# A change to a kernel

A Trainium2 kernel in raw Bass. Each change is traced through the code before it is run; then its result is given, and at the end why.

## The inputs

From the reference program:

~~~python
kernel_name = 'mk_adaln_attn_ffn_d1_seqx_r8_685fd6'
~~~

The reference program's inputs, by name, type and shape:

~~~text
x: float32 [128, 32, 256]
cond_2048: float32 [128, 256]
L0_cond_W_ih: float32 [256, 768]
L0_cond_W_hh: float32 [256, 768]
L0_cond_b_ih: float32 [768]
L0_cond_b_hh: float32 [768]
L0_attn_Wq: float32 [256, 256]
L0_attn_bq: float32 [256]
L0_attn_Wk: float32 [256, 256]
L0_attn_bk: float32 [256]
L0_attn_Wv: float32 [256, 256]
L0_attn_bv: float32 [256]
L0_attn_Wo: float32 [256, 256]
L0_attn_bo: float32 [256]
L0_cond2_coupling: float32 [256, 256]
L0_cond2_bias: float32 [256]
L0_ffn_w_gate: float32 [832, 256]
L0_ffn_w_up: float32 [832, 256]
L0_ffn_w_down: float32 [256, 832]
~~~

## The kernel

This version passes the check below.

~~~python
from contextlib import ExitStack
import concourse.bass as bass
from concourse import mybir
F32 = mybir.dt.float32
BF16 = mybir.dt.bfloat16
ALU = mybir.AluOpType
ACT = mybir.ActivationFunctionType
X = mybir.AxisListType.X
T = 32
B = 128
NI = 832
NK = 7
DT = 0.01
EPSILON = 0.08
ALPHA = 0.7
BETA = 0.8
CLAMP = 20.0
MAGIC = 12582912.0
TINY = 1e-5
class Engine:
    def __init__(self, name, sem):
        self.name, self.sem, self.count, self.todo, self.seen = name, sem, 0, [], {}
    def __call__(self, make, *waits, inc=True):
        need = []
        for w in waits:
            if w is not None and self.seen.get(id(w[0]), 0) < w[1]:
                self.seen[id(w[0])] = w[1]
                need.append(w)
        if inc:
            self.count += 1
        self.todo.append((make, need, inc))
        return (self.sem, self.count)
    def run(self, eng):
        for make, need, inc in self.todo:
            for sem, value in need:
                eng.wait_ge(sem, value)
            ins = make(eng)
            if inc:
                ins.then_inc(self.sem, 1)
def build(nc, xT, condT, wih, whh, bih, bhh, wq, wk, wv, wo, bqkvo, coupT, cbias, wgT, wuT, wdT, out):
    h = DT
    c = h / 2
    K1 = EPSILON * c
    A = K1 * BETA
    SH = ALPHA / BETA
    with ExitStack() as ctx:
        def sb(name, shape, dt=F32):
            return ctx.enter_context(nc.sbuf_tensor(name, shape, dt))
        def sem(name):
            return ctx.enter_context(nc.semaphore(name))
        PS = ctx.enter_context(nc.psum_tensor("PS", [128, 8, 512], F32))
        x_s = sb("x_s", [128, 2, T * B])
        h_s = sb("h_s", [128, 2, T * B])
        q_s = sb("q_s", [128, 2, T * B])
        k_s = sb("k_s", [128, 2, T * B])
        x1n = k_s[:, :, :].rearrange("p c n -> p (c n)").rearrange("p (t d) -> p t d", d=256)
        cond = sb("cond", [128, 2, B])
        wrk = sb("wrk", [128, 4864])
        coup = sb("coup", [128, 2, 256])
        wo_s = sb("wo_s", [128, 2, 256])
        wqkv = sb("wqkv", [128, 3, 2, 256])
        bi = sb("bi", [128, 6])
        bh = sb("bh", [128, 6])
        bg = sb("bg", [128, 6])
        ba = sb("ba", [128, 4, 2])
        cb = sb("cb", [128, 2])
        ident = sb("ident", [128, 128])
        identb = sb("identb", [128, 128], BF16)
        ones = sb("ones", [128, 128])
        wg_q = sb("wg_q", [128, 2, NI], BF16)
        wu_q = sb("wu_q", [128, 2, NI], BF16)
        wd_q = sb("wd_q", [128, NK, 256], BF16)
        wsum = sb("wsum", [128, 4])
        wmean = sb("wmean", [128, 4])
        wscale = sb("wscale", [128, 4])
        wdeq = sb("wdeq", [128, 4])
        big = sb("big", [128, 9216])
        s_pe, s_act, s_dve, s_pool = sem("s_pe"), sem("s_act"), sem("s_dve"), sem("s_pool")
        PE, AC, DV, PO = (Engine("tensor", s_pe), Engine("scalar", s_act),
                          Engine("vector", s_dve), Engine("gpsimd", s_pool))
        SP = Engine("sync", None)
        dma_sems = []
        def load(dst, src, *waits):
            s = sem(f"ld{len(dma_sems)}")
            dma_sems.append(s)
            SP(lambda e: e.dma_start(dst, src).then_inc(s, 16), *waits, inc=False)
            return (s, 16)
        kp = lambda d: d.rearrange("(k p) n -> p k n", p=128)
        xv = xT.rearrange("(k p) t b -> p k t b", p=128)
        whh_s = wrk[:, 0:1536].rearrange("p (k n) -> p k n", k=2)
        wih_s = wrk[:, 1536:3072].rearrange("p (k n) -> p k n", k=2)
        l_wih = load(wih_s, kp(wih))
        l_x = []
        def load_x(n):
            dst = x_s[:, :, n * 512:(n + 1) * 512].rearrange("p k (t b) -> p k t b", b=B)
            l_x.append([load(dst[:, k], xv[:, k, 4 * n:4 * n + 4, :]) for k in range(2)])
        load_x(0)
        l_bi, l_bh = load(bi[:, :], bih), load(bh[:, :], bhh)
        l_whh = load(whh_s, kp(whh))
        l_cond = load(cond[:, :, :], kp(condT))
        l_ba = load(ba[:, :, :], bqkvo)
        l_wqkv = [load(wqkv[:, i], kp(w)) for i, w in enumerate((wq, wk, wv))]
        load_x(1)
        wstage = wrk[:, 3072:3072 + 2 * NI]
        l_wg = load(wstage.rearrange("p (k n) -> p k n", k=2), kp(wgT))
        for n in range(2, 8):
            load_x(n)
        l_wo = load(wo_s[:, :, :], kp(wo))
        l_coup = load(coup[:, :, :], kp(coupT))
        l_cb = load(cb[:, :], cbias)
        t_o = PO(lambda e: e.memset(ones[:, :], 1.0))
        t_i = PO(lambda e: e.memset(ident[:, :], 0.0))
        t_id = PO(lambda e: e.affine_select(out=ident[:, :], in_=ident[:, :], compare_op=ALU.not_equal, fill=1.0,
                                            base=0, pattern=[[-1, 128]], channel_multiplier=1), t_i)
        t_idb = PO(lambda e: e.tensor_copy(identb[:, :], ident[:, :]), t_id)
        t_bg = DV(lambda e: e.tensor_tensor(bg[:, 0:4], bi[:, 0:4], bh[:, 0:4], ALU.add), l_bi, l_bh)
        t_bg = DV(lambda e: e.tensor_copy(bg[:, 4:6], bi[:, 4:6]), l_bi)
        def quantise(i, src, dst, loaded, size):
            t = DV(lambda e: e.tensor_reduce(wsum[:, i:i + 1], src, X, ALU.add, apply_absolute_value=True), loaded)
            t = PE(lambda e: e.matmul(PS[:, 7, i:i + 1], ones[:, :], wsum[:, i:i + 1], start=True, stop=True), t, t_o)
            t = DV(lambda e: e.tensor_scalar(wmean[:, i:i + 1], PS[:, 7, i:i + 1], 1.0 / size, TINY,
                                             ALU.mult, ALU.max), t)
            t_m = t
            t = DV(lambda e: e.reciprocal(wscale[:, i:i + 1], wmean[:, i:i + 1]), t)
            DV(lambda e: e.tensor_scalar(wdeq[:, i:i + 1], wmean[:, i:i + 1], 1.0 / 127.0, None, ALU.mult), t_m)
            t2 = DV(lambda e: e.tensor_scalar(dst, src, wscale[:, i:i + 1], 0.5, ALU.mult, ALU.is_gt), t)
            t1 = DV(lambda e: e.tensor_scalar(src, src, wscale[:, i:i + 1], -0.5, ALU.mult, ALU.is_lt), t2)
            return DV(lambda e: e.tensor_tensor(dst, dst, src, ALU.subtract), t1)
        gi = big[:, 0:6144].rearrange("p (r m n) -> p r m n", r=2, m=6)
        g_ar, g_r, g_u, g_v, g_n, g_az, g_z, g_o, g_zh, g_a, g_h0, g_h1 = (
            big[:, 6144 + 256 * i:6144 + 256 * (i + 1)] for i in range(12))
        bulk_free = [None] * 4
        bulk_n = [0]
        def bulk(weight, moving, evacuate, *waits):
            slot = bulk_n[0] % 4
            bulk_n[0] += 1
            bank = 3 + slot
            for k in range(2):
                t = PE(lambda e, k=k: e.matmul(PS[:, bank, :], weight(k), moving(k), start=k == 0, stop=k == 1),
                       bulk_free[slot], *waits, inc=k == 1)
            def later():
                bulk_free[slot] = evacuate(PS[:, bank, :], t)
                return bulk_free[slot]
            return later
        t_gi = {}
        gi_read = [None, None]
        def gi_unit(n, m):
            later = bulk(lambda k: wih_s[:, k, m * 128:(m + 1) * 128], lambda k: x_s[:, k, n * 512:(n + 1) * 512],
                           lambda p, t: AC(lambda e: e.activation(gi[:, n % 2, m, :], p, ACT.Identity,
                                                                  bias=bg[:, m:m + 1]), t, t_bg, gi_read[n % 2]),
                           l_wih, *l_x[n])
            def evac():
                t_gi[n] = later()
            return evac
        t_h = {}
        def qk_unit(n, i):
            w, m = divmod(i, 2)
            dst = (q_s, k_s)[w][:, m, :].rearrange("p (b t) -> p b t", t=T)[:, :, 4 * n:4 * n + 4]
            return bulk(lambda k: wqkv[:, w, k, m * 128:(m + 1) * 128], lambda k: hb[:, k, :, 4 * n:4 * n + 4],
                        lambda p, t: AC(lambda e: e.activation(dst, p.rearrange("p (b t) -> p b t", t=4),
                                                               ACT.Identity, bias=ba[:, w, m:m + 1]), t, l_ba),
                        l_wqkv[w], t_h[4 * n + 3])
        for m in range(6):
            gi_unit(0, m)()
        hprev = lambda k: cond[:, k, :]
        hfull = cond[:, :, :]
        tk_prev = t_wz = None
        hb = h_s[:, :, :].rearrange("p k (b t) -> p k b t", t=T)
        t_hp = l_cond
        t_ar = t_az = t_u = None
        PR, PN, PZ = PS[:, 0, 0:256], PS[:, 1, 0:256], PS[:, 2, 0:256]
        two = lambda a: a.rearrange("p (m n) -> p m n", m=2)
        t_oz = None
        fill = []
        t_qk = None
        for t in range(T):
            n, col = t // 4, (t % 4) * B
            gis = gi[:, n % 2, :, col:col + B]
            tk = {}
            for name, bank, m0, free in (("r", 0, 0, t_ar), ("n", 1, 4, t_u), ("z", 2, 2, t_az)):
                for m in range(2):
                    for k in range(2):
                        tk[name] = PE(lambda e, bank=bank, m=m, m0=m0, k=k, hp=hprev: e.matmul(
                            PS[:, bank, m * 128:(m + 1) * 128], whh_s[:, k, (m0 + m) * 128:(m0 + m + 1) * 128],
                            hp(k), start=k == 0, stop=k == 1), free, t_hp, l_whh, inc=(m, k) == (1, 1))
            if t % 4 == 0:
                fill = [(gi_unit, n + 1, m) for m in range(6)] if n < 7 else []
                if n > 0:
                    fill = [f for i in range(4) for f in fill[i * 3 // 2:(i + 1) * 3 // 2] + [(qk_unit, n - 1, i)]]
            share = -(-len(fill) // (4 - t % 4))
            evacs = [f(*a) for f, *a in fill[:share]]
            fill = fill[share:]
            t_ar = DV(lambda e, g=gis: e.tensor_tensor(two(g_ar), two(PR), g[:, 0:2], ALU.add), tk["r"], t_gi[n])
            t_r = AC(lambda e: e.activation(g_r, g_ar, ACT.Sigmoid), t_ar)
            for m in range(2):
                t_u = DV(lambda e, m=m: e.scalar_tensor_tensor(
                    g_u[:, m * 128:(m + 1) * 128], PN[:, m * 128:(m + 1) * 128], bh[:, 4 + m:5 + m],
                    g_r[:, m * 128:(m + 1) * 128], ALU.add, ALU.mult), t_r, tk["n"])
            t_v = DV(lambda e, g=gis: e.tensor_tensor(two(g_v), two(g_u), g[:, 4:6], ALU.add), t_u)
            t_n = AC(lambda e: e.activation(g_n, g_v, ACT.Tanh), t_v)
            t_az = DV(lambda e, g=gis: e.tensor_tensor(two(g_az), two(PZ), g[:, 2:4], ALU.add), tk["z"], t_oz)
            gi_read[n % 2] = t_az
            t_z = AC(lambda e: e.activation(g_z, g_az, ACT.Sigmoid), t_az)
            t_oz = AC(lambda e: e.activation(g_o, g_az, ACT.Sigmoid, scale=-1.0), t_az)
            t_zh = PO(lambda e, hf=hfull: e.tensor_tensor(two(g_zh), two(g_z), hf, ALU.mult), t_z, t_hp)
            t_a = DV(lambda e: e.tensor_tensor(g_a, g_n, g_o, ALU.mult), t_n, t_oz)
            hnew = two((g_h0, g_h1)[t % 2])
            t_hp = DV(lambda e, hn=hnew: e.tensor_tensor(hn, two(g_a), two(g_zh), ALU.add), t_a, t_zh,
                      t_h.get(t - 2), tk_prev)
            tk_prev = tk["z"]
            t_h[t] = PO(lambda e, hn=hnew, t=t: e.tensor_copy(hb[:, :, :, t], hn), t_hp)
            hprev = lambda k, hn=hnew: hn[:, k]
            hfull = hnew
            for f in evacs:
                t_qk = f() or t_qk
            if t == 4:
                t_wg = quantise(0, wstage, wg_q[:, :, :].rearrange("p k n -> p (k n)"),
                                l_wg, NI * 256)
                l_wu = load(wstage.rearrange("p (k n) -> p k n", k=2), kp(wuT), t_wg)
            if t == 8:
                t_wu = quantise(1, wstage, wu_q[:, :, :].rearrange("p k n -> p (k n)"),
                                l_wu, NI * 256)
            if t == 8:
                wdst = wrk[:, 3072:3072 + 1792]
                t_wz = DV(lambda e: e.memset(wrk[64:128, 3072 + 1536:3072 + 1792], 0.0), t_wu)
                wdv = wdst.rearrange("p (k n) -> p k n", k=NK)
                l_wd = [load(wdv[:, 0:6], wdT[0:768, :].rearrange("(k p) n -> p k n", p=128), t_wu),
                        load(wdv[0:64, 6], wdT[768:832, :], t_wu)]
            if t == 13:
                DV(lambda e: e.tensor_scalar(wsum[:, 3:4], wsum[:, 0:1], 1.0, None, ALU.mult), t_wz, l_wd[0], l_wd[1])
                t_wd = quantise(2, wdst, wd_q[:, :, :].rearrange("p k n -> p (k n)"), l_wd[0], NI * 256)
        for i in range(4):
            t_qk = qk_unit(7, i)()
        Vs = [big[:, 1024 * r:1024 * (r + 1)].rearrange("p (g n) -> p g n", g=4) for r in range(2)]
        PT = [big[:, 2048 + 2048 * r:4096 + 2048 * r].rearrange("p (u n) -> p u n", u=16) for r in range(2)]
        Sc, Sm, Ee, Pn = (big[:, 6144 + 512 * i:6656 + 512 * i].rearrange("p (u n) -> p u n", u=16)
                          for i in range(4))
        mx, sm, ri = (big[:, 8192 + 16 * i:8208 + 16 * i] for i in range(3))
        t_old = [t_hp, gi_read[0], gi_read[1], t_oz, t_h[T - 1]]
        t_zero = [PO(lambda e, r=r: e.memset(PT[r][:, :, :], 0.0), *t_old) for r in range(2)]
        banks = PS[:, 0:4, :].rearrange("p g n -> p (g n)").rearrange("p (u n) -> p u n", u=16)
        feats = PS[:, 5:7, :].rearrange("p g n -> p (g n)").rearrange("p (g k n) -> p g k n", g=4, k=2)
        bc = lambda v: v.rearrange("p (u o) -> p u o", o=1).broadcast_to([128, 16, 32])
        quads = [slice(32 * j, 32 * j + 32) for j in range(4)]
        a_S, a_V, a_Vp, a_sc, a_sm, a_e, a_p, a_PT, a_pv, a_F, a_o = ({} for _ in range(11))
        def unit(g, hd):
            return (hd % 2) * 8 + g * 2 + hd // 2
        def a_scores(i):
            for g in range(4):
                for hd in range(4):
                    a, kk, cc, u = 64 * (hd % 2), hd // 2, (4 * i + g) * 128, unit(g, hd)
                    a_S[i] = PE(lambda e, a=a, kk=kk, cc=cc, u=u: e.matmul(
                        PS[:, u // 4, u % 4 * 128:(u % 4 + 1) * 128], q_s[a:a + 64, kk, cc:cc + 128],
                        k_s[a:a + 64, kk, cc:cc + 128], start=True, stop=True),
                        t_qk, t_az, bulk_free[0], a_sc.get(i - 1), inc=hd == 3 and g == 3)
        def a_values(i, hf):
            for g in (2 * hf, 2 * hf + 1):
                for k in range(2):
                    r = PE(lambda e, k=k, g=g: e.matmul(
                        PS[:, 4, (g % 2) * 256:(g % 2) * 256 + 256], h_s[:, k, (4 * i + g) * 128:(4 * i + g + 1) * 128],
                        wqkv[:, 2, k, :], start=k == 0, stop=k == 1), a_V.get("free"), t_h[T - 1], bulk_free[1],
                        l_wqkv[2], inc=k == 1)
            a_Vp[i, hf] = r
        def a_keep_values(i, hf):
            a_V["free"] = a_V[i] = AC(lambda e: e.activation(
                Vs[i % 2][:, 2 * hf:2 * hf + 2, :].rearrange("p g n -> p (g n)"), PS[:, 4, :], ACT.Copy),
                a_Vp[i, hf], a_pv.get(i - 2), *t_old)
        def a_keep_scores(i):
            for r in quads:
                a_sc[i] = AC(lambda e, r=r: e.activation(Sc[r], banks[r, :, r], ACT.Copy, scale=0.5),
                             a_S[i], a_sm.get(i - 1), *t_old)
        def a_maximum(i):
            r = DV(lambda e: e.tensor_reduce(mx, Sc, X, ALU.max), a_sc[i], *t_old)
            a_sm[i] = DV(lambda e: e.tensor_tensor(Sm, Sc, bc(mx), ALU.subtract), r, a_e.get(i - 1))
        def a_exp(i):
            a_e[i] = AC(lambda e: e.activation(Ee, Sm, ACT.Exp), a_sm[i], a_p.get(i - 1))
        def a_normal(i):
            r = DV(lambda e: e.tensor_reduce(sm, Ee, X, ALU.add), a_e[i])
            r = DV(lambda e: e.reciprocal(ri, sm), r)
            a_p[i] = DV(lambda e: e.tensor_tensor(Pn, Ee, bc(ri), ALU.mult), r)
        def a_turn(i):
            for r in quads:
                a_PT[i] = DV(lambda e, r=r: e.transpose(PT[i % 2][r, :, r], Pn[r, :, :]), a_p[i], t_zero[i % 2],
                             a_pv.get(i - 2))
        def a_feats(i):
            for g in range(4):
                for hd in range(4):
                    a, off = 64 * (hd % 2), ((g % 2) * 2 + hd // 2) * 128
                    a_pv[i] = PE(lambda e, a=a, g=g, hd=hd, off=off: e.matmul(
                        PS[a:a + 64, 5 + g // 2, off:off + 128], Vs[i % 2][:, g, hd * 64:(hd + 1) * 64],
                        PT[i % 2][:, unit(g, hd), :], start=True, stop=True),
                        a_PT[i], a_V[i], a_F.get(i - 1), bulk_free[2], bulk_free[3], inc=hd == 3 and g == 3)
        def a_keep_feats(i):
            for kk in range(2):
                a_F[i] = AC(lambda e, kk=kk: e.activation(
                    q_s[:, kk, i * 512:(i + 1) * 512].rearrange("p (g n) -> p g n", g=4), feats[:, :, kk, :],
                    ACT.Identity, bias=ba[:, 2, kk:kk + 1]), a_pv[i], a_S[i])
        def a_project(i, m):
            for k in range(2):
                r = PE(lambda e, k=k: e.matmul(
                    PS[:, 7, :], wo_s[:, k, m * 128:(m + 1) * 128], q_s[:, k, i * 512:(i + 1) * 512],
                    start=k == 0, stop=k == 1), a_F[i], a_o.get("free"), l_wo, t_wd, inc=k == 1)
            a_o[i, m] = r
        def a_add(i, m):
            xd = x_s[:, m, :].rearrange("p (t b) -> p t b", b=B)[:, :, 16 * i:16 * i + 16]
            a_o["free"] = DV(lambda e: e.scalar_tensor_tensor(
                xd, PS[:, 7, :].rearrange("p (b t) -> p t b", t=T), ba[:, 3, m:m + 1], xd,
                ALU.add, ALU.add), a_o[i, m])
        for i in range(10):
            now, one, two_ = i < 8, 0 <= i - 1 < 8, 0 <= i - 2 < 8
            if now:
                a_scores(i)
                a_values(i, 0)
            if two_:
                a_project(i - 2, 0)
            if now:
                a_keep_scores(i)
                a_keep_values(i, 0)
                a_values(i, 1)
                a_maximum(i)
                a_exp(i)
                a_keep_values(i, 1)
            if two_:
                a_add(i - 2, 0)
                a_project(i - 2, 1)
            if now:
                a_normal(i)
            if two_:
                a_add(i - 2, 1)
            if now:
                a_turn(i)
            if one:
                a_feats(i - 1)
                a_keep_feats(i - 1)
        t_x1 = a_o["free"]
        t_cb = DV(lambda e: e.tensor_scalar(cb[:, :], cb[:, :], SH, None, ALU.subtract), l_cb)
        x1_bank, x1_done, t_dd = {}, {}, {}
        def x1_turn(n):
            bank = 2 + n % 4
            for j in range(4):
                r = PE(lambda e, j=j: e.transpose(
                    PS[:, bank, j * 128:(j + 1) * 128], x_s[:, j % 2, (2 * n + j // 2) * B:(2 * n + j // 2 + 1) * B],
                    ident[:, :]), t_x1, x1_bank.get(n % 4), t_id, a_sc[7], a_V[7], a_F[7], inc=j == 3)
            x1_done[n] = r
        def x1_keep(n):
            bank = 2 + n % 4
            dst = x1n[:, 2 * n:2 * n + 2, :].rearrange("p t d -> p (t d)")
            x1_bank[n % 4] = AC(lambda e: e.activation(dst, PS[:, bank, :], ACT.Copy), x1_done[n], a_S[7])
        def drive(n):
            for k in range(2):
                t_dd[n] = AC(lambda e, k=k: e.activation(
                    x_s[:, k, n * 512:(n + 1) * 512], x_s[:, k, n * 512:(n + 1) * 512], ACT.Identity,
                    bias=cb[:, k:k + 1]), t_cb, x1_done[2 * n + 1])
        for n in (0, 1):
            x1_turn(n)
        drive(0)
        for n in (0, 1):
            x1_keep(n)
        def PQ(make, *waits):
            return PO(make, *waits, (s_pool, PO.count))
        pos = [0]
        h_all = h_s[:, :, :].rearrange("p k n -> p (k n)")
        def take(n):
            if pos[0] < 8192 < pos[0] + n:
                pos[0] = 8192
            a, at = (h_all, pos[0]) if pos[0] < 8192 else (big, pos[0] - 8192)
            pos[0] += n
            return a[:, at:at + n]
        qn = [take(256) for _ in range(3)]
        pn = [take(256) for _ in range(2)]
        qs = [take(256) for _ in range(3)]
        th = [take(256) for _ in range(2)]
        sq = [take(256) for _ in range(2)]
        w_ = [take(256) for _ in range(2)]
        G = [take(256) for _ in range(2)]
        m1, B1, B2, u3, B3, u4, Z = (take(256) for _ in range(7))
        s1, s2, s3, pa = take(256), take(256), take(256), take(256)
        qf = take(256)
        ob = [take(256) for _ in range(2)]
        sg, hN, hf = take(NI), take(NI), take(NI)
        coups = [take(512).rearrange("p (k n) -> p k n", k=2) for _ in range(3)]
        idents = {}
        for name in ("q2", "Z", "q3"):
            idents[name] = take(128)
        idents["1"] = ident[:, :]
        sm_ = take(32)
        mag = take(2)
        qi = take(128).bitcast(BF16)
        qiT = [take(128).bitcast(BF16).rearrange("p (k n) -> p k n", k=2) for _ in range(2)]
        hq = take(NI // 2).bitcast(BF16)
        hqT = take(NK * 64).bitcast(BF16).rearrange("p (k n) -> p k n", k=NK)
        assert pos[0] <= 8192 + 9216
        n2 = 1 - A + A * A
        pc = 1 - (A / 3) * (1 + 2 * (1 - A) + 2 * n2 + (1 - 2 * A * n2))
        qc = (K1 / 3) - (A / 3) * (2 * K1 - 2 * A * K1 + 2 * A * A * K1)
        cA, cB, cC = coups
        t_old = (s_act, AC.count)
        t_mag = DV(lambda e: e.memset(mag, MAGIC), t_old, (s_pe, PE.count))
        for dst, f in ((cA, c), (cB, 2 * c), (cC, c / 3)):
            t_cp = DV(lambda e, dst=dst, f=f: e.tensor_scalar(dst, coup[:, :, :], f, None, ALU.mult), l_coup, t_mag)
        for name, f in (("q2", -2 * c * K1), ("Z", -1 / 3), ("q3", (2 - 2 * c * K1) / 3)):
            t_cp = DV(lambda e, name=name, f=f: e.tensor_scalar(idents[name], ident[:, :], f, None, ALU.mult), t_id)
        condf = cond[:, :, :].rearrange("p k n -> p (k n)")
        t_q = DV(lambda e: e.tensor_copy(qn[2], condf), t_mag)
        t_p_ = DV(lambda e: e.tensor_scalar(pn[1], condf, SH, None, ALU.subtract), t_mag)
        q, p = qn[2], pn[1]
        t_G = PQ(lambda e: e.tensor_tensor(two(G[0]), x_s[:, :, 0:B], two(pn[1]), ALU.subtract), t_p_, t_dd[0])
        L = {}
        F = [{} for _ in range(T)]
        def scales(src, base, deqs, *waits):
            col = lambda i: sm_[:, base + i:base + i + 1]
            t = DV(lambda e: e.tensor_reduce(col(0), src, X, ALU.max, apply_absolute_value=True), *waits)
            t = DV(lambda e: e.tensor_scalar(col(0), col(0), TINY, None, ALU.max), t)
            t1 = DV(lambda e: e.reciprocal(col(1), col(0)), t)
            for i, d in enumerate(deqs):
                t2 = DV(lambda e, i=i, d=d: e.tensor_scalar(col(2 + i), col(0), wdeq[:, d:d + 1], None, ALU.mult), t)
            t1 = DV(lambda e: e.tensor_scalar(col(1), col(1), 127.0, None, ALU.mult), t1)
            return t1, t2
        bfb = lambda bank, a, n: PS[:, bank, a:a + n // 2].bitcast(BF16)
        pq, pqi, pg, pu, ph, po = (PS[:, 6, 0:256], bfb(6, 256, 256), PS[:, 2:4, 0:416], PS[:, 4:6, 0:416],
                                   bfb(7, 0, NK * 128), PS[:, 7, 0:256])
        half = lambda a: a.rearrange("p (s n) -> p s n", s=2)
        def f_turn_q(t):
            for k in range(2):
                r = PE(lambda e, k=k: e.transpose(pq[:, k * 128:(k + 1) * 128], qn[t % 3][:, k * 128:(k + 1) * 128],
                                                  ident[:, :]), F[t]["q"], L.get("qf"), L.get("qiT"), inc=k == 1)
            L["b6"] = L["qn", t % 3] = r
        def f_scale_q(t):
            F[t]["s1"], F[t]["d1"] = scales(pq, 4 * (t % 4), (0, 1), L["b6"])
            L["sc"] = F[t]["d1"]
        def f_mult_q(t):
            L["qf"] = F[t]["qf"] = AC(lambda e: e.activation(
                qf, pq, ACT.Identity, scale=sm_[:, 4 * (t % 4) + 1:4 * (t % 4) + 2], bias=mag[:, 0:1]),
                F[t]["s1"], t_mag, L.get("qi"))
        def f_round_q(t):
            L["qi"] = F[t]["qi"] = DV(lambda e: e.tensor_scalar(qi, qf, MAGIC, None, ALU.subtract), F[t]["qf"],
                                      L.get("qiTp"))
        def f_turn_qi(t):
            for k in range(2):
                r = PE(lambda e, k=k: e.transpose(pqi[:, k * 128:(k + 1) * 128], qi[:, k * 128:(k + 1) * 128],
                                                  identb[:, :]), F[t]["qi"], L["qf"], t_idb, inc=k == 1)
            L["b6"] = L["qiTp"] = r
        def f_keep_qi(t):
            L["qiT"] = F[t]["qiT"] = AC(lambda e: e.activation(
                qiT[t % 2], pqi.rearrange("p (k n) -> p k n", k=2), ACT.Copy), L["b6"], L.get("sc"),
                L.get(("up", t % 2)))
        def f_gate(t):
            for s in range(2):
                for k in range(2):
                    r = PE(lambda e, s=s, k=k: e.matmul(pg[:, s], qiT[t % 2][:, k, :],
                                                        wg_q[:, k, s * 416:(s + 1) * 416],
                                                        start=k == 0, stop=k == 1),
                           F[t]["qiT"], L.get("sg"), x1_bank[0], x1_bank[1], inc=(s, k) == (1, 1))
            F[t]["g"] = r
        def f_silu(t):
            L["sg"] = F[t]["sg"] = AC(lambda e: e.activation(
                half(sg), pg, ACT.Silu, scale=sm_[:, 4 * (t % 4) + 2:4 * (t % 4) + 3]), F[t]["g"], F[t]["d1"],
                L.get("hN"))
        def f_up(t):
            for s in range(2):
                for k in range(2):
                    r = PE(lambda e, s=s, k=k: e.matmul(pu[:, s], qiT[t % 2][:, k, :],
                                                        wu_q[:, k, s * 416:(s + 1) * 416],
                                                        start=k == 0, stop=k == 1),
                           F[t]["qiT"], L.get("hN"), x1_bank[2], x1_bank[3], inc=(s, k) == (1, 1))
            F[t]["u"] = L["up", t % 2] = r
        def f_mult_h(t):
            L["hN"] = F[t]["hN"] = DV(lambda e: e.scalar_tensor_tensor(
                half(hN), pu, sm_[:, 4 * (t % 4) + 3:4 * (t % 4) + 4], half(sg), ALU.mult, ALU.mult),
                F[t]["u"], F[t]["sg"], L.get("hf"))
        def f_scale_h(t):
            F[t]["s2"], F[t]["d2"] = scales(hN, 16 + 4 * (t % 4), (2,), F[t]["hN"])
        def f_mult_hs(t):
            L["hf"] = F[t]["hf"] = AC(lambda e: e.activation(
                hf, hN, ACT.Identity, scale=sm_[:, 17 + 4 * (t % 4):18 + 4 * (t % 4)], bias=mag[:, 0:1]),
                F[t]["s2"], L.get("hq"))
        def f_round_h(t):
            L["hq"] = F[t]["hq"] = AC(lambda e: e.activation(hq, hf, ACT.Copy, bias=-MAGIC), F[t]["hf"],
                                      L.get("hqTp"))
        def f_turn_h(t):
            for k in range(NK):
                n = min(128, NI - k * 128)
                r = PE(lambda e, k=k, n=n: e.transpose(ph[0:n, k * 128:(k + 1) * 128], hq[:, k * 128:k * 128 + n],
                                                       identb[:, :]), F[t]["hq"], L.get("o"), inc=k == NK - 1)
            F[t]["hqTp"] = L["hqTp"] = r
        def f_keep_h(t):
            AC(lambda e: e.activation(hqT[:, 0:6, :], ph[:, 0:768].rearrange("p (k n) -> p k n", k=6), ACT.Copy),
               F[t]["hqTp"], L.get("down"))
            F[t]["hqT"] = AC(lambda e: e.activation(hqT[0:64, 6, :], ph[0:64, 768:896], ACT.Copy))
        def f_down(t):
            for k in range(NK):
                n = min(128, NI - k * 128)
                r = PE(lambda e, k=k, n=n: e.matmul(po, hqT[0:n, k, :], wd_q[0:n, k, :],
                                                    start=k == 0, stop=k == NK - 1), F[t]["hqT"], inc=k == NK - 1)
            F[t]["down"] = L["down"] = r
        def f_out(t):
            o = ob[t % 2]
            L["o"] = DV(lambda e: e.scalar_tensor_tensor(o, po, sm_[:, 18 + 4 * (t % 4):19 + 4 * (t % 4)],
                                                         x1n[:, t, :], ALU.mult, ALU.add),
                        F[t]["down"], F[t]["d2"], L.get(("out", t % 2)))
            SP(lambda e: e.dma_start(out[:, t, :], o).then_inc(s_out[t % 2], 16), L["o"], inc=False)
            L["out", t % 2] = (s_out[t % 2], 16 * (t // 2 + 1))
        s_out = [sem("s_out0"), sem("s_out1")]
        PLAN = {"v": {1: f_scale_q, 3: f_round_q, 10: f_mult_h, 11: f_scale_h, 17: f_out},
                "a": {2: f_mult_q, 5: f_keep_qi, 8: f_silu, 12: f_mult_hs, 13: f_round_h, 15: f_keep_h},
                "p": {0: f_turn_q, 4: f_turn_qi, 7: f_gate, 9: f_up, 14: f_turn_h, 16: f_down}}
        def fillers(engine, slot):
            for k in sorted(PLAN[engine], reverse=True):
                tile, rest = divmod(slot - k, 4)
                if rest == 0 and 1 <= tile <= T:
                    PLAN[engine][k](tile - 1)
        tq = [t_q, t_q]
        qi_ = q
        ps_read = [t_mag, t_mag]
        R = {}
        for t in range(T):
            q, p, g = qn[(t - 1) % 3], pn[(t - 1) % 2], G[t % 2]
            qx, px = qn[t % 3], pn[t % 2]
            t_qf = tq[1]
            for s in range(4):
                slot = 4 * t + s
                cs = (c, c, 2 * c, c / 3)[s]
                cw = (cA, cA, cB, cC)[s]
                b = s % 2
                tt = [AC(lambda e, qi_=qi_, m=m, b=b: e.activation(th[b][:, m * 128:(m + 1) * 128],
                                                                   qi_[:, m * 128:(m + 1) * 128], ACT.Tanh),
                         tq[m], R.get(("th", b))) for m in range(2)]
                t_sq = AC(lambda e, qi_=qi_, b=b: e.activation(sq[b], qi_, ACT.Square), R.get(("sq", b)))
                if s == 0:
                    t_B1 = DV(lambda e, q=q, g=g: e.scalar_tensor_tensor(B1, g, c, q, ALU.mult, ALU.add),
                              t_G, tq[1], R.get("B1"))
                    t_m1 = DV(lambda e, q=q, p=p: e.scalar_tensor_tensor(m1, p, -BETA, q, ALU.mult, ALU.add))
                    t_u3 = DV(lambda e, p=p, g=g: e.scalar_tensor_tensor(u3, p, A * (1 - A), g, ALU.mult, ALU.add))
                    t_B2 = DV(lambda e: e.scalar_tensor_tensor(B2, m1, -c * K1, B1, ALU.mult, ALU.add),
                              t_m1, R.get("B2"))
                    bases = [("1", B1, t_B1)]
                elif s == 1:
                    bases = [("1", B2, t_B2)]
                    t_u4 = DV(lambda e, p=p, g=g: e.scalar_tensor_tensor(u4, p, 2 * A * n2, g, ALU.mult, ALU.add))
                    R["G", t % 2] = t_u4
                    t_B3 = DV(lambda e, q=q: e.scalar_tensor_tensor(B3, u3, 2 * c, q, ALU.mult, ALU.add), t_u3,
                              R.get("B3"))
                    t_Z = DV(lambda e, q=q: e.scalar_tensor_tensor(Z, u4, -c, q, ALU.mult, ALU.add), t_u4,
                             R.get("Z"))
                elif s == 2:
                    bases = [("1", B3, t_B3), ("q2", qs[0], t_q2)]
                    t_Z = DV(lambda e: e.scalar_tensor_tensor(Z, qs[0], -(1 + 2 * c * K1 * A), Z, ALU.mult, ALU.add),
                             t_Z, t_q2)
                else:
                    bases = [("Z", Z, t_Z), ("q3", qs[1], t_q3)]
                fillers("v", slot)
                def add(m, i, n, w, x, *waits):
                    return PE(lambda e: e.matmul(PS[:, m, 0:128], w, x[:, 0:128], start=i == 0, stop=i == n - 1),
                              *waits, ps_read[m] if i == 0 else None, inc=i == n - 1)
                cm = lambda a, m: a[:, m * 128:(m + 1) * 128]
                n = 2 + len(bases)
                if s == 0:
                    order = [(0, "k0"), (1, "k0"), (0, "k1"), (0, 0), (1, "k1"), (1, 0)]
                else:
                    order = [(m, i) for i in range(len(bases)) for m in range(2)]
                    order += [(0, "k0"), (1, "k0"), (0, "k1"), (1, "k1")]
                done, ps_t = [0, 0], [None, None]
                for m, what in order:
                    if what in ("k0", "k1"):
                        k = int(what[1])
                        r = add(m, done[m], n, cw[:, k, m * 128:(m + 1) * 128], cm(th[b], k), tt[k], t_cp)
                    else:
                        name, x, tx = bases[what]
                        r = add(m, done[m], n, idents[name], cm(x, m), tx, t_cp)
                    done[m] += 1
                    if done[m] == n:
                        ps_t[m] = r
                R["th", b] = ps_t[1]
                R[("B1", "B2", "B3", "Z")[s]] = ps_t[1]
                sub = 3.0 if s < 3 else 3.0 + 3.0 / c
                t_w = DV(lambda e, qi_=qi_, b=b, sub=sub: e.scalar_tensor_tensor(
                    w_[b], sq[b], sub, qi_, ALU.subtract, ALU.mult), t_sq)
                R["sq", b] = t_w
                nxt = (qs[0], qs[1], qs[2], qx)[s]
                nt = []
                for m in range(2):
                    r = DV(lambda e, nxt=nxt, m=m, cs=cs, b=b: e.scalar_tensor_tensor(
                        cm(nxt, m), cm(w_[b], m), -cs / 3, PS[:, m, 0:128], ALU.mult, ALU.add),
                        ps_t[m], t_w, R.get(("q", s)), L.get(("qn", t % 3)) if s == 3 else None,
                        R.get(("qp", t % 3)) if s == 3 else None, R.get(("qe", s)))
                    ps_read[m] = r
                    nt.append(r)
                if s == 3:
                    nt = [DV(lambda e, nxt=nxt, m=m: e.tensor_scalar(cm(nxt, m), cm(nxt, m), CLAMP, -CLAMP,
                                                                    ALU.min, ALU.max), nt[m]) for m in range(2)]
                if s == 0:
                    t_q2 = nt[1]
                if s == 1:
                    t_q3 = nt[1]
                if s == 0:
                    r1 = PQ(lambda e, p=p: e.tensor_scalar(s1, p, pc, 0.0, ALU.mult, ALU.add))
                    r2 = PQ(lambda e, q=q: e.tensor_scalar(s2, q, qc, 0.0, ALU.mult, ALU.add), t_qf)
                    R["qp", (t - 1) % 3] = r2
                    PQ(lambda e: e.tensor_tensor(pa, s1, s2, ALU.add), r1, r2)
                else:
                    cf = (0, (2 * K1 / 3) * n2, (2 * K1 / 3) * (1 - A), K1 / 3)[s]
                    r = PQ(lambda e, x=qs[s - 1], cf=cf: e.tensor_scalar(s3, x, cf, 0.0, ALU.mult, ALU.add), tq[1])
                    R["q", s - 1] = r
                    PQ(lambda e: e.tensor_tensor(pa, pa, s3, ALU.add), r)
                    if s == 3:
                        r = PQ(lambda e, px=px: e.tensor_scalar(px, pa, CLAMP - SH, -CLAMP - SH, ALU.min, ALU.max),
                               t_u4)
                        if t < T - 1:
                            t_G = PQ(lambda e, px=px, t=t: e.tensor_tensor(
                                two(G[(t + 1) % 2]), x_s[:, :, (t + 1) * B:(t + 2) * B], two(px), ALU.subtract),
                                r, R.get(("G", (t + 1) % 2)), t_dd[(t + 1) // 4])
                R["qe", s - 1] = ps_t[1]
                qi_, tq = nxt, nt
                fillers("a", slot)
                fillers("p", slot)
                if slot < 7:
                    for n in (2 * slot + 2, 2 * slot + 3):
                        x1_turn(n)
                if 1 <= slot < 8:
                    drive(slot)
                    for n in (2 * slot, 2 * slot + 1):
                        x1_keep(n)
            F[t]["q"] = tq[1]
        for slot in range(4 * T, 4 * T + 18):
            for engine in "vap":
                fillers(engine, slot)
        SP(lambda e: e.wait_ge(s_out[0], 16 * 16), inc=False)
        SP(lambda e: e.wait_ge(s_out[1], 16 * 16), inc=False)
        block = ctx.enter_context(nc.Block())
        for E in (PE, AC, DV, PO, SP):
            def body(eng, E=E):
                E.run(eng)
            {"tensor": block.tensor, "scalar": block.scalar, "vector": block.vector, "gpsimd": block.gpsimd,
             "sync": block.sync}[E.name](body)
def kernel(x, cond_2048, L0_cond_W_ih, L0_cond_W_hh, L0_cond_b_ih, L0_cond_b_hh, L0_attn_Wq, L0_attn_bq,
           L0_attn_Wk, L0_attn_bk, L0_attn_Wv, L0_attn_bv, L0_attn_Wo, L0_attn_bo, L0_cond2_coupling,
           L0_cond2_bias, L0_ffn_w_gate, L0_ffn_w_up, L0_ffn_w_down):
    import numpy as np
    import concourse.bacc as bacc
    from concourse import mybir as mb
    from concourse.bass_utils import run_bass_kernel_spmd
    def cols(b):
        return np.asarray(b).reshape(-1, 128).T
    arrays = {
        "xT": np.asarray(x).transpose(2, 1, 0),
        "condT": np.asarray(cond_2048).T,
        "wih": L0_cond_W_ih, "whh": L0_cond_W_hh,
        "bih": cols(L0_cond_b_ih), "bhh": cols(L0_cond_b_hh),
        "wq": L0_attn_Wq, "wk": L0_attn_Wk, "wv": L0_attn_Wv, "wo": L0_attn_Wo,
        "bqkvo": np.stack([cols(L0_attn_bq), cols(L0_attn_bk), cols(L0_attn_bv), cols(L0_attn_bo)], 1),
        "coupT": np.asarray(L0_cond2_coupling).T,
        "cbias": cols(L0_cond2_bias),
        "wgT": np.asarray(L0_ffn_w_gate).T, "wuT": np.asarray(L0_ffn_w_up).T, "wdT": np.asarray(L0_ffn_w_down).T,
    }
    arrays = {f"in_{k}": np.ascontiguousarray(v) for k, v in arrays.items()}
    nc = bacc.Bacc("TRN2", target_bir_lowering=False, num_devices=1)
    args = [nc.dram_tensor(k, v.shape, mb.dt.from_np(v.dtype), kind="ExternalInput").ap() for k, v in arrays.items()]
    out = nc.dram_tensor("out", (128, 32, 256), mb.dt.float32, kind="ExternalOutput").ap()
    build(nc, *args, out)
    r = run_bass_kernel_spmd(nc, [arrays], core_ids=[0])
    return r.results[0]["out"]
~~~

## The check

Each version is built for the chip and then run in the instruction-level simulator with its race detector on. The run must end, and the outputs must be finite and agree with the reference within bounds. A version can fail by a data race, a semaphore race, a deadlock, NaN or inf, wrong values, a read of memory that it has not written, or a refusal by the build. The simulator fills memory that was never written with NaN and refuses most reads of bytes that still belong to an earlier tile.

## Change 1, to the kernel above

~~~diff
--- before.py
+++ after.py
@@ -73,7 +73,6 @@
         wsum = sb("wsum", [128, 4])
         wmean = sb("wmean", [128, 4])
         wscale = sb("wscale", [128, 4])
-        wdeq = sb("wdeq", [128, 4])
         big = sb("big", [128, 9216])
         s_pe, s_act, s_dve, s_pool = sem("s_pe"), sem("s_act"), sem("s_dve"), sem("s_pool")
         PE, AC, DV, PO = (Engine("tensor", s_pe), Engine("scalar", s_act),
@@ -120,9 +119,7 @@
             t = PE(lambda e: e.matmul(PS[:, 7, i:i + 1], ones[:, :], wsum[:, i:i + 1], start=True, stop=True), t, t_o)
             t = DV(lambda e: e.tensor_scalar(wmean[:, i:i + 1], PS[:, 7, i:i + 1], 1.0 / size, TINY,
                                              ALU.mult, ALU.max), t)
-            t_m = t
             t = DV(lambda e: e.reciprocal(wscale[:, i:i + 1], wmean[:, i:i + 1]), t)
-            DV(lambda e: e.tensor_scalar(wdeq[:, i:i + 1], wmean[:, i:i + 1], 1.0 / 127.0, None, ALU.mult), t_m)
             t2 = DV(lambda e: e.tensor_scalar(dst, src, wscale[:, i:i + 1], 0.5, ALU.mult, ALU.is_gt), t)
             t1 = DV(lambda e: e.tensor_scalar(src, src, wscale[:, i:i + 1], -0.5, ALU.mult, ALU.is_lt), t2)
             return DV(lambda e: e.tensor_tensor(dst, dst, src, ALU.subtract), t1)
@@ -373,7 +370,7 @@
         sq = [take(256) for _ in range(2)]
         w_ = [take(256) for _ in range(2)]
         G = [take(256) for _ in range(2)]
-        m1, B1, B2, u3, B3, u4, Z = (take(256) for _ in range(7))
+        m1, B1, B2, u3, B3, u4, Z, qu = (take(256) for _ in range(8))
         s1, s2, s3, pa = take(256), take(256), take(256), take(256)
         qf = take(256)
         ob = [take(256) for _ in range(2)]
@@ -407,15 +404,19 @@
         t_G = PQ(lambda e: e.tensor_tensor(two(G[0]), x_s[:, :, 0:B], two(pn[1]), ALU.subtract), t_p_, t_dd[0])
         L = {}
         F = [{} for _ in range(T)]
-        def scales(src, base, deqs, *waits):
-            col = lambda i: sm_[:, base + i:base + i + 1]
-            t = DV(lambda e: e.tensor_reduce(col(0), src, X, ALU.max, apply_absolute_value=True), *waits)
-            t = DV(lambda e: e.tensor_scalar(col(0), col(0), TINY, None, ALU.max), t)
-            t1 = DV(lambda e: e.reciprocal(col(1), col(0)), t)
-            for i, d in enumerate(deqs):
-                t2 = DV(lambda e, i=i, d=d: e.tensor_scalar(col(2 + i), col(0), wdeq[:, d:d + 1], None, ALU.mult), t)
-            t1 = DV(lambda e: e.tensor_scalar(col(1), col(1), 127.0, None, ALU.mult), t1)
-            return t1, t2
+        def scales(src, base, w0, n, ready, keep):
+            col = lambda i, n=1: sm_[:, base + i:base + i + n]
+            t = {}
+            def biggest():
+                t[0] = DV(lambda e: e.tensor_reduce(col(0), src, X, ALU.max, apply_absolute_value=True), ready())
+            def inverse():
+                t[1] = DV(lambda e: e.tensor_scalar(col(0), col(0), TINY, 1.0 / 127.0, ALU.max, ALU.mult), t[0])
+            def scale():
+                t[2] = DV(lambda e: e.reciprocal(col(1), col(0)), t[1])
+            def factors():
+                t[3] = DV(lambda e: e.tensor_scalar(col(2, n), wmean[:, w0:w0 + n], col(0), None, ALU.mult), t[1])
+                keep(t[0], t[2], t[3])
+            return [biggest, inverse, scale, factors]
         bfb = lambda bank, a, n: PS[:, bank, a:a + n // 2].bitcast(BF16)
         pq, pqi, pg, pu, ph, po = (PS[:, 6, 0:256], bfb(6, 256, 256), PS[:, 2:4, 0:416], PS[:, 4:6, 0:416],
                                    bfb(7, 0, NK * 128), PS[:, 7, 0:256])
@@ -426,8 +427,14 @@
                                                   ident[:, :]), F[t]["q"], L.get("qf"), L.get("qiT"), inc=k == 1)
             L["b6"] = L["qn", t % 3] = r
         def f_scale_q(t):
-            F[t]["s1"], F[t]["d1"] = scales(pq, 4 * (t % 4), (0, 1), L["b6"])
-            L["sc"] = F[t]["d1"]
+            def keep(read, s1, d1):
+                F[t]["s1"], F[t]["d1"] = s1, d1
+            b6 = L["b6"]
+            parts = scales(pq, 4 * (t % 4), 0, 2, lambda: b6, keep)
+            def biggest():
+                parts[0]()
+                L["sc"] = (s_dve, DV.count)
+            return [biggest] + parts[1:]
         def f_mult_q(t):
             L["qf"] = F[t]["qf"] = AC(lambda e: e.activation(
                 qf, pq, ACT.Identity, scale=sm_[:, 4 * (t % 4) + 1:4 * (t % 4) + 2], bias=mag[:, 0:1]),
@@ -469,7 +476,9 @@
                 half(hN), pu, sm_[:, 4 * (t % 4) + 3:4 * (t % 4) + 4], half(sg), ALU.mult, ALU.mult),
                 F[t]["u"], F[t]["sg"], L.get("hf"))
         def f_scale_h(t):
-            F[t]["s2"], F[t]["d2"] = scales(hN, 16 + 4 * (t % 4), (2,), F[t]["hN"])
+            def keep(read, s2, d2):
+                F[t]["s2"], F[t]["d2"] = s2, d2
+            return scales(hN, 16 + 4 * (t % 4), 2, 1, lambda: F[t]["hN"], keep)
         def f_mult_hs(t):
             L["hf"] = F[t]["hf"] = AC(lambda e: e.activation(
                 hf, hN, ACT.Identity, scale=sm_[:, 17 + 4 * (t % 4):18 + 4 * (t % 4)], bias=mag[:, 0:1]),
@@ -504,13 +513,20 @@
         PLAN = {"v": {1: f_scale_q, 3: f_round_q, 10: f_mult_h, 11: f_scale_h, 17: f_out},
                 "a": {2: f_mult_q, 5: f_keep_qi, 8: f_silu, 12: f_mult_hs, 13: f_round_h, 15: f_keep_h},
                 "p": {0: f_turn_q, 4: f_turn_qi, 7: f_gate, 9: f_up, 14: f_turn_h, 16: f_down}}
-        def fillers(engine, slot):
+        def fillers(engine, slot, among=()):
+            mine = []
             for k in sorted(PLAN[engine], reverse=True):
                 tile, rest = divmod(slot - k, 4)
                 if rest == 0 and 1 <= tile <= T:
-                    PLAN[engine][k](tile - 1)
-        tq = [t_q, t_q]
-        qi_ = q
+                    f = PLAN[engine][k]
+                    mine += f(tile - 1) if f in (f_scale_q, f_scale_h) else [lambda f=f, tile=tile: f(tile - 1)]
+            among = list(among)
+            while mine or among:
+                for todo in (mine, among):
+                    if todo:
+                        todo.pop(0)()
+        tq = tqt = [t_q, t_q]
+        qi_ = qt = q
         ps_read = [t_mag, t_mag]
         R = {}
         for t in range(T):
@@ -522,33 +538,40 @@
                 cs = (c, c, 2 * c, c / 3)[s]
                 cw = (cA, cA, cB, cC)[s]
                 b = s % 2
-                tt = [AC(lambda e, qi_=qi_, m=m, b=b: e.activation(th[b][:, m * 128:(m + 1) * 128],
-                                                                   qi_[:, m * 128:(m + 1) * 128], ACT.Tanh),
-                         tq[m], R.get(("th", b))) for m in range(2)]
-                t_sq = AC(lambda e, qi_=qi_, b=b: e.activation(sq[b], qi_, ACT.Square), R.get(("sq", b)))
+                tt = [AC(lambda e, qt=qt, m=m, b=b: e.activation(th[b][:, m * 128:(m + 1) * 128],
+                                                                   qt[:, m * 128:(m + 1) * 128], ACT.Tanh),
+                         tqt[m], R.get(("th", b))) for m in range(2)]
+                t_sq = AC(lambda e, qi_=qi_, b=b: e.activation(sq[b], qi_, ACT.Square), tq[1], R.get(("sq", b)))
+                V = {}
+                def stt(name, out, x, f, y, *waits):
+                    def go():
+                        V[name] = DV(lambda e: e.scalar_tensor_tensor(out, x, f, y, ALU.mult, ALU.add),
+                                     *[w() if callable(w) else w for w in waits])
+                    return go
                 if s == 0:
-                    t_B1 = DV(lambda e, q=q, g=g: e.scalar_tensor_tensor(B1, g, c, q, ALU.mult, ALU.add),
-                              t_G, tq[1], R.get("B1"))
-                    t_m1 = DV(lambda e, q=q, p=p: e.scalar_tensor_tensor(m1, p, -BETA, q, ALU.mult, ALU.add))
-                    t_u3 = DV(lambda e, p=p, g=g: e.scalar_tensor_tensor(u3, p, A * (1 - A), g, ALU.mult, ALU.add))
-                    t_B2 = DV(lambda e: e.scalar_tensor_tensor(B2, m1, -c * K1, B1, ALU.mult, ALU.add),
-                              t_m1, R.get("B2"))
-                    bases = [("1", B1, t_B1)]
+                    t_g, t_q1, rB = t_G, tq[1], [R.get(k) for k in ("B1", "B2", "B3", "Z")]
+                    mains = [stt("m1", m1, p, -BETA, q, t_q1), stt("B1", B1, g, c, q, t_g, rB[0]),
+                             stt("u3", u3, p, A * (1 - A), g), stt("u4", u4, p, 2 * A * n2, g),
+                             stt("B2", B2, m1, -c * K1, B1, lambda: V["B1"], rB[1])]
+                elif s == 1:
+                    mains = [stt("B3", B3, u3, 2 * c, q, t_u3, R.get("B3")), stt("Z", Z, u4, -c, q, t_u4, R.get("Z"))]
+                elif s == 2:
+                    mains = [stt("Z", Z, qs[0], -(1 + 2 * c * K1 * A), Z, t_Z, t_q2)]
+                else:
+                    mains = []
+                fillers("v", slot, mains)
+                if s == 0:
+                    bases = [("1", B1, V["B1"])]
+                    t_B2, t_u3, t_u4 = V["B2"], V["u3"], V["u4"]
+                    R["G", t % 2] = t_u4
                 elif s == 1:
                     bases = [("1", B2, t_B2)]
-                    t_u4 = DV(lambda e, p=p, g=g: e.scalar_tensor_tensor(u4, p, 2 * A * n2, g, ALU.mult, ALU.add))
-                    R["G", t % 2] = t_u4
-                    t_B3 = DV(lambda e, q=q: e.scalar_tensor_tensor(B3, u3, 2 * c, q, ALU.mult, ALU.add), t_u3,
-                              R.get("B3"))
-                    t_Z = DV(lambda e, q=q: e.scalar_tensor_tensor(Z, u4, -c, q, ALU.mult, ALU.add), t_u4,
-                             R.get("Z"))
+                    t_B3, t_Z = V["B3"], V["Z"]
                 elif s == 2:
                     bases = [("1", B3, t_B3), ("q2", qs[0], t_q2)]
-                    t_Z = DV(lambda e: e.scalar_tensor_tensor(Z, qs[0], -(1 + 2 * c * K1 * A), Z, ALU.mult, ALU.add),
-                             t_Z, t_q2)
+                    t_Z = V["Z"]
                 else:
                     bases = [("Z", Z, t_Z), ("q3", qs[1], t_q3)]
-                fillers("v", slot)
                 def add(m, i, n, w, x, *waits):
                     return PE(lambda e: e.matmul(PS[:, m, 0:128], w, x[:, 0:128], start=i == 0, stop=i == n - 1),
                               *waits, ps_read[m] if i == 0 else None, inc=i == n - 1)
@@ -576,18 +599,19 @@
                 t_w = DV(lambda e, qi_=qi_, b=b, sub=sub: e.scalar_tensor_tensor(
                     w_[b], sq[b], sub, qi_, ALU.subtract, ALU.mult), t_sq)
                 R["sq", b] = t_w
-                nxt = (qs[0], qs[1], qs[2], qx)[s]
+                nxt = (qs[0], qs[1], qs[2], qu)[s]
                 nt = []
                 for m in range(2):
                     r = DV(lambda e, nxt=nxt, m=m, cs=cs, b=b: e.scalar_tensor_tensor(
                         cm(nxt, m), cm(w_[b], m), -cs / 3, PS[:, m, 0:128], ALU.mult, ALU.add),
-                        ps_t[m], t_w, R.get(("q", s)), L.get(("qn", t % 3)) if s == 3 else None,
-                        R.get(("qp", t % 3)) if s == 3 else None, R.get(("qe", s)))
+                        ps_t[m], t_w, R.get(("q", s)), R.get(("qe", s)))
                     ps_read[m] = r
                     nt.append(r)
+                tqt, qt = nt, nxt
                 if s == 3:
-                    nt = [DV(lambda e, nxt=nxt, m=m: e.tensor_scalar(cm(nxt, m), cm(nxt, m), CLAMP, -CLAMP,
-                                                                    ALU.min, ALU.max), nt[m]) for m in range(2)]
+                    r = DV(lambda e, qx=qx: e.tensor_scalar(qx, qu, CLAMP, -CLAMP, ALU.min, ALU.max), nt[1],
+                           L.get(("qn", t % 3)), R.get(("qp", t % 3)))
+                    nt, nxt = [r, r], qx
                 if s == 0:
                     t_q2 = nt[1]
                 if s == 1:
~~~

### Trace

1. The hunks in order.
- `wdeq` is dropped, both the buffer and its writer in `quantise`.
- `take` gains one 256-column buffer, `qu`.
- `scales` becomes four deferred parts. It now reads `wmean`, and `keep` records the tokens.
- `f_scale_q` and `f_scale_h` return lists of parts. `L["sc"]` becomes the token of the reduce.
- `fillers` interleaves its own list with `among`.
- `tqt` and `qt` feed Tanh, while Square waits `tq[1]`.
- The DVE base updates become `stt` closures. In s == 0 the order is now m1, B1, u3, u4, B2, and u4 has moved from s == 1 to s == 0.
- The s == 3 result goes to `qu`, and one clamp then writes `qx`.

2. Space. The blocks before `sg` number 16 (`qn` to `G`), then 8, 4, 1 and 2, which is 31, so 7936 columns. `sg` would end at 8768, past 8192, so it jumps to 8192. The old position was 7680, and 7680 + 832 = 8512 jumped as well. The layout in `big` is unchanged and `qu` lies in `h_s`, so the assert holds.

3. Does `scales` keep its values? `inverse` gives max(m, TINY)/127, and its reciprocal is 127/max. `factors` multiplies `wmean[:, w0:w0+n]` by that column, which equals the old wmean/127 times max. Columns 0 and 1 serve gate and up, column 2 serves down, and all were written by `quantise`. `factors` waits t[1], a much later DVE count than those writes. The operands are a [128, 2] input with a [128, 1] scalar, which is legal.

4. Are the tokens set in time? `keep` runs in `factors`, inside the same `fillers("v", ...)` call. For the first tile `f_scale_q` runs at slot 5 and `f_mult_q` at slot 6. `b6` is captured when the list is built. At slot 4·tile the PE list runs k=4 before k=0, so `b6` is the newest `f_turn_q`. `F[t]["hN"]` is set one slot before k=11 uses it.

5. Bank 6: `f_keep_qi` waits `L["sc"]`, now the reduce only. Of the four parts only the reduce reads `pq`; the others read `sm_` and `wmean`. At slot 9 the v list runs before the a list, so the token is that of the reduce for the next tile, which closes the DVE against ACT pair.

6. Interleaving. Slots with s == 1 hold f_out and four scale parts, mixed with B3 and Z. Slots with s == 2 mix f_mult_h with Z. Slots with s == 3 have no mains. `V` is filled before `bases` reads it, and `lambda: V["B1"]` is called after B1 is appended. No KeyError arises.

7. `qu`: Tanh of the next step reads `qu` after `tqt[m]`, and the clamp reads it after `nt[1]`. The next `qu` write waits `ps_t[m]`, four stages on, and PE reached that behind the Tanh results. `qx` is written after `L.get(("qn", t % 3))` and `R.get(("qp", t % 3))`. Square waits the clamp. Tanh beyond 20 is saturated, so leaving out the clamp there changes nothing that matters.

8. The s == 0 group: who orders the reads of `p`?
- Old order: B1 came first with `t_G, tq[1], R.get("B1")`. `t_G` is a Pool count above the one that writes `px`, so m1, without a wait of its own, came behind the px write.
- New order: `stt("m1", m1, p, -BETA, q, t_q1)` is first. Its only wait is `t_q1`, a DVE count. The wait on `t_g` belongs to B1, one instruction later.

9. Run t = 0 to t = 1. In t = 0, s = 3, Pool issues s3 (waiting for `qs[2]`), the pa addition, then `px` into pn[0] (waiting `t_u4`), then G[1]. In t = 1, `p = pn[0]`, and DVE issues m1 once the clamp of t = 0 is complete. Does anything carry the Pool count of `px` to DVE before that?
- The DVE waits in s = 3 of t = 0 are `t_sq` (ACT), `ps_t[m]` (PE), `t_w`, `nt[1]`, `R.get(("q", 3))` (never set), `R.get(("qe", 3))` (never set), `L.get(("qn", 0))` and `R.get(("qp", 0))`. The last is absent at t = 0; in general it is the Pool token `r2` from step t-2, too old to cover this `px`.
- Through PE: its matmuls wait Tanh tokens, DVE base tokens, `t_cp` and `ps_read`, none of them a Pool token of this step.
- Through ACT: Tanh waits `tqt` and `R["th"]`, Square waits `tq[1]` and `R["sq"]`, also not Pool.
- `Engine.seen` only drops waits already made, so no hidden wait exists.
So the Pool write of pn[0] and the DVE read by m1 have no ordering between them. The Trainium skill's architecture page says the engines are independent and synchronise only through semaphores.

10. Middle trip t = 16: `p = pn[1]`, written by Pool at the end of t = 15, while m1 waits only the DVE clamp of t = 15. The gap is the same. Trip 31 repeats it with pn[0].

11. Trip t = 0 by itself: pn[1] is written by the DVE instruction `t_p_`, issued right after `t_q`, and m1 waits `t_q` only. That is also a same-engine read after write without a wait, which the VectorE page of the Trainium skill calls unsafe even with the DRAIN. The old B1 covered it through `t_G`, since `t_G` waited `t_p_`.

12. The rest of the group: u3 and u4 follow B1's `t_g` in the DVE queue, so `p` and `g` are covered. `px` waits `t_u4`, later than m1 in DVE order, and G reuse waits `R["G", ...]`. Moving u4 to s == 0 is harmless, since the previous step's Z has long read u4.

13. Weighing. Scales, bank 6, `qu` and interleaving hold. The lost cover of `p` for m1 is present in every trip, whatever the timing happens to be, and a detector of unordered accesses should report it. Stale values would be only a secondary effect. The forecast is a data race on `pn`.

Verdict before the run: it fails with a data race (chance of passing: 4 in 100).

### Result

The version failed with a data race.

~~~text
RaceCondition: Single-core race (core 0)
READ(h_s) without proper synchronization with prior op WRITE(h_s) which is DVE instruction #344, but this READ is only synchronized with DVE instructions through #343.
Prior Instruction I-6011 : DVE TensorScalarPtr out=[dt.float32@h_s_set+1024:[[8192, 128], [1, 256]]] in=[dt.float32@cond_set:[[256, 128], [1, 256]], 0.8749999999999999] op0=AluOpType.subtract reverse0=False op1=AluOpType.bypass reverse1=False apply_transpose=False is_tensor_scalar_addr=False is_scalar_tensor_tensor=False is_tensor_tensor_scan=False negate_second_output=False  update:S[s_dve]++1
Current Instruction I-6013 : DVE TensorScalarPtr wait:S[s_dve]>=343 out=[dt.float32@h_s_set+4096:[[8192, 128], [1, 256]]] in=[dt.float32@h_s_set+1024:[[8192, 128], [1, 256]], -0.8, dt.float32@h_s_set+512:[[8192, 128], [1, 256]]] op0=AluOpType.mult reverse0=False op1=AluOpType.add reverse1=False apply_transpose=False is_tensor_scalar_addr=False is_scalar_tensor_tensor=True is_tensor_tensor_scan=False negate_second_output=False  update:S[s_dve]++1
~~~

## Trying a fix

Step 11 found it: the write of pn[1] (h_s_set+1024) is t_p_, DVE #344, while m1 (h_s_set+4096) waits s_dve>=343, which is t_q. Steps 9 and 10 name the later trips. m1 needs t_g, which covers both cases; widening t_q1 alone would leave Pool's px open.

~~~diff
--- before.py
+++ after.py
@@ -551,5 +551,5 @@
                 if s == 0:
                     t_g, t_q1, rB = t_G, tq[1], [R.get(k) for k in ("B1", "B2", "B3", "Z")]
-                    mains = [stt("m1", m1, p, -BETA, q, t_q1), stt("B1", B1, g, c, q, t_g, rB[0]),
+                    mains = [stt("m1", m1, p, -BETA, q, t_g, t_q1), stt("B1", B1, g, c, q, t_g, rB[0]),
                              stt("u3", u3, p, A * (1 - A), g), stt("u4", u4, p, 2 * A * n2, g),
                              stt("B2", B2, m1, -c * K1, B1, lambda: V["B1"], rB[1])]
~~~

The Pool instruction behind t_g waits t_p_ at t = 0 and px afterwards, so m1 and every later read of p are covered. No cycle arises: the Pool work behind t_g needs only the previous step's values, and B1 already waited for it in the same queue. B1 keeps its wait, which seen drops. The reuse of G, u4, qu and bank 6 traces clean, so the remaining risk is a fault hidden behind the first. Chance of passing: 91 in 100.

The patched version passed the check.

The pass confirms that `t_g` ahead of `m1` satisfies the check in every trip; the patched version was not run on a chip. It cures the fault. It gives up `m1` running before Pool's `G` is done, while `B1`, next in that queue, needs `G` anyway. Putting `B1` back first would also serve, but only if it carried `t_q1` as well, since `B1` reads `q`. The forecast's "needs only the previous step's values" is false: `t_G` also waits `t_dd`, an ACT token.

## Why change 1 failed

Matmuls on TensorE apart, issue order on one queue does not show that an earlier write is complete: a read needs a wait that covers its writer, on the same engine or another, or, for a write by the same engine, an explicit drain in between. Before the change `B1` led the group, and its wait on `t_G` covered `m1` behind it.

On a chip harm is possible. The VectorE page of the Trainium skill says the DRAIN does not make a same-engine read after write safe; the stale tail columns it reports are for a copy of the tail alone, while `m1` streams all of `p`.

The trace in hindsight. The forecast of a data race on `pn` was right. Step 11 names the pair that the run met first. Steps 8 to 10 found the Pool-to-DVE gap of later trips; the code supports it, but the failing run stopped before reaching it. Steps 8, 9 and 11 decide the case and hold. The patched version adds only `t_g`, so its pass also settles that scales, bank 6, `qu` and the interleaving satisfy the check together, though no run tested any of them alone.

To carry over. When instructions on one queue are reordered and waits stay attached to individual ones, check that each instruction still has, on itself or on an instruction in front of it in that queue, every wait its operands need, including a wait for an earlier write by the same engine.
